# A change to a kernel

A Trainium2 kernel in raw Bass. Each change is traced through the code before it is run; then its result is given, and at the end why.

## The inputs

The reference program's inputs, by name, type and shape:

~~~text
x: float32 [32, 128, 2048]
cond_128: float32 [32, 128]
fside_S_0: float32 [128]
L0_cond_weight: float32 [128, 32, 9]
L0_cond_c_weight: float32 [128, 128]
L1_cond_W0: float32 [128, 128]
L1_cond_b0: float32 [128]
L1_cond_W1: float32 [128, 128]
L1_cond_b1: float32 [128]
L1_cond_W2: float32 [128, 8]
L1_cond_b2: float32 [8]
L1_cond_weight: float32 [8, 128, 128, 1]
L1_cond_bias_k: float32 [8, 128]
L2_cond_weight: float32 [128, 32, 9]
L2_cond_c_weight: float32 [128, 128]
L3_cond_W0: float32 [128, 128]
L3_cond_b0: float32 [128]
L3_cond_W1: float32 [128, 128]
L3_cond_b1: float32 [128]
L3_cond_W2: float32 [128, 8]
L3_cond_b2: float32 [8]
L3_cond_weight: float32 [8, 128, 128, 1]
L3_cond_bias_k: float32 [8, 128]
~~~

## The kernel

This version passes the check below. Lines that stand in the diff are not repeated here, as marked.

~~~python
from contextlib import ExitStack
# ... lines 2 to 10 stand in the diff
G = 4
CG = P // G
K = 9
PH = P // CG
N = L // PH
NE = 8
REACH = 3
# ... lines 18 to 23 stand in the diff
        def sb(name, shape, dt=F32):
            return ctx.enter_context(nc.sbuf_tensor(name, shape, dt))
        def sem(name):
            return ctx.enter_context(nc.semaphore(name))
        cond_t = sb("cond_t", [P, NB])
# ... lines 29 to 34 stand in the diff
        w2 = [sb(f"w2_{l}", [P, NE]) for l in range(2)]
        b0 = [sb(f"b0_{l}", [P, 1]) for l in range(2)]
# ... lines 37 to 42 stand in the diff
        top = [sb(f"top{l}", [NB, 1]) for l in range(2)]
        expo = [sb(f"expo{l}", [NB, NE]) for l in range(2)]
        total = [sb(f"total{l}", [NB, 1]) for l in range(2)]
        att = [sb(f"att{l}", [NB, NE]) for l in range(2)]
        att_diag = [sb(f"att_diag{l}", [NB, NB, NE]) for l in range(2)]
# ... lines 48 to 101 stand in the diff
            def load_x(b, s):
                sp.dma_start(x_in[s][:], t["x"][bass.ds(b, 1), :, :].rearrange("b c l -> (b c) l")
                             ).then_inc(x_loaded[s], 16)
            def move_x(i, s):
# ... lines 106 to 122 stand in the diff
                    for s in range(NS):
                        move_x(i + 1, s)
                for s in range(NS):
                    b = sample(i, s)
# ... lines 127 to 138 stand in the diff
            for s in range(NS):
# ... lines 140 to 155 stand in the diff
                half, n = NE // 2, 1
                while half:
                    pool.wait_ge(pool_step, done + n)
# ... lines 159 to 342 stand in the diff
    by_group = w.reshape(G, CG, CG, K)
    for p in range(PH):
        for q in range(PH):
            for m in range(REACH):
                tap = PH * (m - 1) + p - q + K // 2
                if 0 <= tap < K:
                    t[p, :, :, q, m, :] = by_group[:, :, :, tap].transpose(2, 0, 1)
    return t.reshape(P, G, PH, REACH, CG)
def kernel(**inputs):
    import numpy as np
    import concourse.bacc as bacc
    from concourse.bass_utils import run_bass_kernel_spmd
    a = {k: np.asarray(v) for k, v in inputs.items()}
    lay = {"x": a["x"], "cond_t": a["cond_128"].T, "fside": a["fside_S_0"].reshape(P, 1),
           "eye": np.eye(P, dtype=np.float32)}
# ... lines 358 to 369 stand in the diff
         for k, v in lay.items()}
    out = nc.dram_tensor("out", (NB, P, L), F32, kind="ExternalOutput").ap()
    build(nc, t, out)
    r = run_bass_kernel_spmd(nc, [{f"in_{k}": v for k, v in lay.items()}], core_ids=[0])
    return r.results[0]["out"]
~~~

## The check

Each version is built for the chip and then run in the instruction-level simulator with its race detector on. The run must end, and the outputs must be finite and agree with the reference within bounds. A version can fail by a data race, a semaphore race, a deadlock, NaN or inf, wrong values, a read of memory that it has not written, or a refusal by the build. The simulator fills memory that was never written with NaN and refuses most reads of bytes that still belong to an earlier tile.

## Change 1, to the kernel above

~~~diff
--- before.py
+++ after.py
@@ -2,9 +2,12 @@
 import concourse.bass as bass
 from concourse import mybir
 F32 = mybir.dt.float32
+F16 = mybir.dt.float16
+I32 = mybir.dt.int32
 ALU = mybir.AluOpType
 ACT = mybir.ActivationFunctionType
 AX = mybir.AxisListType
+MAX = bass.bass_isa.ReduceOp.max
 P = 128
 NB = 32
 L = 2048
@@ -18,6 +21,18 @@
 NS = 2
 PAIRS = NB // NS
 MOVES = PH * G
+HI, LO = 0, 1
+PASSES = ((HI, HI), (HI, LO), (LO, HI))
+EXPONENT = 0x7F800000
+VALUE_TOP = 2.0 ** 14
+WEIGHT_TOP = 2.0 ** 13
+TINY = 2.0 ** -60
+S_X, S_MIX0, S_CONV1, S_MIX1, S_OUT, S_MORE = 0, 1, 2, 3, 4, 5
+NSC = S_MORE + G - 1
+B_CONV = (0, 2)
+B_MIX0 = (1, 4, 5, 6)
+B_MIX1 = 3
+NBIAS = NSC - 1
 def build(nc, t, out):
     ctx = ExitStack()
     with ctx:
@@ -29,6 +44,7 @@
         eye = sb("eye_sb", [P, P])
         fside = sb("fside_sb", [P, 1])
         toep = [sb(f"toep{l}", [P, G, PH, REACH, CG]) for l in range(2)]
+        conv_rows = [sb(f"conv_rows{l}", [P, CG * K]) for l in range(2)]
         cw_t = [sb(f"cw_t{l}", [P, P]) for l in range(2)]
         w0 = [sb(f"w0_{l}", [P, P]) for l in range(2)]
         w1 = [sb(f"w1_{l}", [P, P]) for l in range(2)]
@@ -37,6 +53,7 @@
         b1 = [sb(f"b1_{l}", [P, 1]) for l in range(2)]
         b2 = [sb(f"b2_{l}", [NB, NE]) for l in range(2)]
         experts = [sb(f"experts{l}", [P, NE, P]) for l in range(2)]
+        expert_rows = sb("expert_rows", [P, NE, P])
         bias_k = [sb(f"bias_k{l}", [NE, P]) for l in range(2)]
         hid = [sb(f"hid{l}", [P, 2, NB]) for l in range(2)]
         logit = [sb(f"logit{l}", [NB, NE]) for l in range(2)]
@@ -48,54 +65,89 @@
         att_t = [sb(f"att_t{l}", [NE, NB]) for l in range(2)]
         ones = sb("ones", [NB, P])
         att_all = [sb(f"att_all{l}", [P, NB, NE]) for l in range(2)]
-        biases = sb("biases", [P, NB, 3 + G])
-        bias_now = [sb(f"bias_now{s}", [P, 3 + G]) for s in range(NS)]
+        eye_scaled = [sb(f"eye_scaled{l}", [P, P]) for l in range(2)]
+        toep_half = [sb(f"toep_half{l}", [P, 2, G, PH, REACH, CG], F16) for l in range(2)]
+        biases = sb("biases", [P, NB, NBIAS])
+        row_top = sb("row_top", [P, NE])
+        toep_max = sb("toep_max", [P, 2])
+        stats = sb("stats", [P, 9])
+        stats_all = sb("stats_all", [P, 9])
+        weight_scale = sb("weight_scale", [P, 4])
+        weight_undo = sb("weight_undo", [P, 4])
+        grow = sb("grow", [P, NSC])
+        shift = sb("shift", [P, NSC])
         x_in = [sb(f"x_in{s}", [P, L]) for s in range(NS)]
-        x_ph = [sb(f"x_ph{s}", [P, PH, N]) for s in range(NS)]
-        conv_in = [[sb(f"conv_in{l}_{s}", [P, G, N + 2]) for s in range(NS)] for l in range(2)]
-        mix_in = [[sb(f"mix_in{l}_{s}", [P, PH, N]) for s in range(NS)] for l in range(2)]
+        x_max = [sb(f"x_max{s}", [P, 1]) for s in range(NS)]
+        x_seen = [sb(f"x_seen{s}", [P, 1]) for s in range(NS)]
+        x_all = [sb(f"x_all{s}", [P, 1]) for s in range(NS)]
+        bound = [sb(f"bound{s}", [P, NSC]) for s in range(NS)]
+        power = [sb(f"power{s}", [P, NSC]) for s in range(NS)]
+        scale = [sb(f"scale{s}", [P, NSC]) for s in range(NS)]
+        factor = [sb(f"factor{s}", [P, 4]) for s in range(NS)]
+        affine_next = [sb(f"affine_next{s}", [P, 4 + NBIAS]) for s in range(NS)]
+        affine = [sb(f"affine{s}", [P, 4 + NBIAS]) for s in range(NS)]
+        x_ph = [sb(f"x_ph{s}", [P, 2, PH, N], F16) for s in range(NS)]
+        conv_in = [[sb(f"conv_in{l}_{s}", [P, 2, G, N + 2], F16) for s in range(NS)] for l in range(2)]
+        mix_in = [[sb(f"mix_in{l}_{s}", [P, 2, PH, N], F16) for s in range(NS)] for l in range(2)]
+        value = [sb(f"value{s}", [P, 4, N]) for s in range(NS)]
         y_out = [sb(f"y_out{s}", [P, L]) for s in range(NS)]
         prod = [sb(f"prod{l}", [P, NE, P]) for l in range(2)]
-        mat = [[sb(f"mat{l}_{s}", [P, P]) for s in range(NS)] for l in range(2)]
+        mat = [sb(f"mat{l}", [P, P]) for l in range(2)]
+        mat_half = [[sb(f"mat_half{l}_{s}", [P, 2, P], F16) for s in range(NS)] for l in range(2)]
         banks = [ctx.enter_context(nc.psum_tensor(f"bank{i}", [P, N], F32)) for i in range(8)]
-        loads = []
-        loads.append((cond_t, t["cond_t"]))
+        load_toep = [(toep[0], t["toep0"]), (eye, t["eye"])]
+        load_router = [(cond_t, t["cond_t"])]
         for l in range(2):
-            loads += [(w0[l], t[f"w0_{l}"]), (b0[l], t[f"b0_{l}"]), (w1[l], t[f"w1_{l}"]),
-                      (b1[l], t[f"b1_{l}"]), (w2[l], t[f"w2_{l}"]), (b2[l], t[f"b2_{l}"]),
-                      (bias_k[l], t[f"bias_k{l}"]), (cw_t[l], t[f"cw_t{l}"])]
-        loads += [(eye, t["eye"]), (fside, t["fside"])]
-        for l in range(2):
-            loads += [(toep[l], t[f"toep{l}"]), (experts[l], t[f"experts{l}"])]
-        ALL = 16 * len(loads)
-        consts = sem("consts")
+            load_router += [(w0[l], t[f"w0_{l}"]), (b0[l], t[f"b0_{l}"]), (w1[l], t[f"w1_{l}"]),
+                            (b1[l], t[f"b1_{l}"]), (w2[l], t[f"w2_{l}"]), (b2[l], t[f"b2_{l}"]),
+                            (bias_k[l], t[f"bias_k{l}"]), (cw_t[l], t[f"cw_t{l}"])]
+        load_router += [(fside, t["fside"])]
+        load_rest = [(experts[0], t["experts0"]), (toep[1], t["toep1"]), (experts[1], t["experts1"]),
+                     (conv_rows[0], t["conv_rows0"]), (conv_rows[1], t["conv_rows1"]),
+                     (expert_rows, t["expert_rows"])]
+        toep_loaded = sem("toep_loaded")
+        router_loaded = sem("router_loaded")
+        rest_loaded = sem("rest_loaded")
+        TOEP, ROUTER, REST = 16 * len(load_toep), 16 * len(load_router), 16 * len(load_rest)
         x_loaded = [sem(f"x_loaded{s}") for s in range(NS)]
+        x_max_ready = sem("x_max_ready")
+        x_all_ready = sem("x_all_ready")
+        x_scale_ready = sem("x_scale_ready")
+        x_high = sem("x_high")
         x_split = sem("x_split")
         x_moved = [sem(f"x_moved{s}") for s in range(NS)]
-        conv_done = [sem(f"conv_done{l}") for l in range(2)]
-        mix_done = [sem(f"mix_done{l}") for l in range(2)]
-        mix_in_ready = [sem(f"mix_in_ready{l}") for l in range(2)]
-        conv1_in_ready = sem("conv1_in_ready")
+        affine_ready = sem("affine_ready")
+        product = [sem(f"product{k}") for k in range(4)]
+        valued = [sem(f"valued{k}") for k in range(3)]
+        split = [sem(f"split{k}") for k in range(3)]
         y_ready = sem("y_ready")
         y_stored = [sem(f"y_stored{s}") for s in range(NS)]
         mat_ready = [sem(f"mat_ready{l}") for l in range(2)]
         pool_step = sem("pool_step")
         dve_step = sem("dve_step")
-        act_step = sem("act_step")
-        s_z = sem("mlp_product")
-        s_h = sem("hidden_ready")
-        s_att = sem("att_stage")
-        s_pe = sem("setup_product")
-        setup_dve = sem("setup_dve")
-        bias_ready = sem("bias_ready")
+        ones_ready = sem("ones_ready")
+        borders_zero = sem("borders_zero")
+        toep_max_ready = sem("toep_max_ready")
+        toep_max_all = sem("toep_max_all")
+        toep_ready = sem("toep_ready")
+        stats_ready = sem("stats_ready")
+        stats_reduced = sem("stats_reduced")
+        att_all_ready = sem("att_all_ready")
+        router_product = sem("router_product")
+        router_hidden = sem("router_hidden")
+        logit_ready = sem("logit_ready")
+        exp_ready = sem("exp_ready")
+        att_ready = sem("att_ready")
+        att_t_ready = sem("att_t_ready")
+        spread_product = sem("spread_product")
+        conv_bias_product = sem("conv_bias_product")
+        mix_bias_product = sem("mix_bias_product")
         def sample(i, s):
             return i * NS + s
-        def bias(s, col):
-            return bias_now[s][:, col:col + 1]
-        def each_pair(eng, body):
-            with eng.Fori(0, PAIRS - 1) as i:
-                body(i, False)
-            body(PAIRS - 1, True)
+        def repeats(i):
+            return not isinstance(i, int) or i > 0
+        def layer_input(k, s):
+            return conv_in[1][s][:, :, :, 1:N + 1] if k == 1 else mix_in[k // 2][s][:]
         block = ctx.enter_context(nc.Block())
         @block.sync
         def _(sp):
@@ -106,17 +158,17 @@
                 sp.wait_ge(x_split, sample(i, s) + 1)
                 for p in range(PH):
                     for g in range(G):
-                        sp.dma_start(conv_in[0][s][CG * p:CG * (p + 1), g, 1:N + 1],
-                                     x_ph[s][CG * g:CG * (g + 1), p, :]).then_inc(x_moved[s], 16)
+                        sp.dma_start(conv_in[0][s][CG * p:CG * (p + 1), :, g, 1:N + 1],
+                                     x_ph[s][CG * g:CG * (g + 1), :, p, :]).then_inc(x_moved[s], 16)
             for s in range(NS):
                 load_x(s, s)
-            for dst, src in loads:
-                sp.dma_start(dst[:], src).then_inc(consts, 16)
-            sp.wait_ge(setup_dve, 1)
+            for dst, src in load_toep:
+                sp.dma_start(dst[:], src).then_inc(toep_loaded, 16)
+            for dst, src in load_rest:
+                sp.dma_start(dst[:], src).then_inc(rest_loaded, 16)
+            sp.wait_ge(borders_zero, 1)
             for s in range(NS):
                 move_x(0, s)
-            for s in range(NS):
-                sp.wait_ge(x_split, s + 1)
                 load_x(NS + s, s)
             def pair(i, last):
                 if not last:
@@ -127,12 +179,9 @@
                     sp.wait_ge(y_ready, PH * (b + 1))
                     sp.dma_start(out[bass.ds(b, 1), :, :].rearrange("b c l -> (b c) l"), y_out[s][:]
                                  ).then_inc(y_stored[s], 16)
-            def body(i, last):
-                pair(i, last)
             with sp.Fori(0, PAIRS - 2) as i:
                 pair(i, False)
                 for s in range(NS):
-                    sp.wait_ge(x_split, sample(i + 1, s) + 1)
                     load_x(sample(i + 2, s), s)
             pair(PAIRS - 2, False)
             pair(PAIRS - 1, True)
@@ -140,16 +189,16 @@
                 sp.wait_ge(y_stored[s], 16 * PAIRS)
         @block.gpsimd
         def _(pool):
-            nc.gpsimd.memset(ones[:], 1.0).then_inc(pool_step, 1)
-            pool.wait_ge(s_att, 6)
-            pool.wait_ge(consts, ALL)
-            STEPS = 4
-            def mix_matrix(l, i, s, first):
-                b = sample(i, s)
-                done = (b * 2 + l) * STEPS + 1
-                if not first:
-                    pool.wait_ge(mix_done[l], PH * (b - NS + 1))
-                if s or not first:
+            SUMS = 5
+            def all_reduce(i, s):
+                b = sample(i, s)
+                pool.wait_ge(x_max_ready, b + 1)
+                nc.gpsimd.tensor_tensor(x_seen[s][:], x_max[s][:], x_max[s][:], ALU.add)
+                nc.gpsimd.partition_all_reduce(x_all[s][:], x_max[s][:], P, MAX).then_inc(x_all_ready, 1)
+            def mix_matrix(l, i, s):
+                b = sample(i, s)
+                done = (i * 2 * NS + l * NS + s) * SUMS
+                if s or repeats(i):
                     pool.wait_ge(mat_ready[l], b)
                 weight = att_all[l][:, bass.ds(b, 1), :].rearrange("p b k -> p (b k)").unsqueeze(2).broadcast_to([P, NE, P])
                 nc.gpsimd.tensor_tensor(prod[l][:], experts[l][:], weight, ALU.mult).then_inc(pool_step, 1)
@@ -159,184 +208,342 @@
                     nc.gpsimd.tensor_tensor(prod[l][:, 0:half, :], prod[l][:, 0:half, :],
                                             prod[l][:, half:2 * half, :], ALU.add).then_inc(pool_step, 1)
                     half, n = half // 2, n + 1
+                if repeats(i):
+                    pool.wait_ge(product[2 * l + 1], PH * (b - NS + 1))
                 pool.wait_ge(pool_step, done + n)
-                nc.gpsimd.tensor_tensor(mat[l][s][:], prod[l][:, 0, :], eye[:], ALU.add
+                nc.gpsimd.tensor_tensor(mat_half[l][s][:, HI, :], prod[l][:, 0, :], eye_scaled[l][:], ALU.add)
+                nc.gpsimd.tensor_tensor(mat[l][:], prod[l][:, 0, :], eye_scaled[l][:], ALU.add).then_inc(pool_step, 1)
+                pool.wait_ge(pool_step, done + n + 1)
+                nc.gpsimd.tensor_tensor(mat_half[l][s][:, LO, :], mat[l][:], mat_half[l][s][:, HI, :], ALU.subtract
                                         ).then_inc(mat_ready[l], 1)
-            for s in range(NS):
+            nc.gpsimd.memset(ones[:], 1.0).then_inc(ones_ready, 1)
+            all_reduce(0, 0)
+            pool.wait_ge(toep_max_ready, 1)
+            nc.gpsimd.partition_all_reduce(toep_max[:, 1:2], toep_max[:, 0:1], P, MAX).then_inc(toep_max_all, 1)
+            all_reduce(0, 1)
+            pool.wait_ge(stats_ready, 1)
+            nc.gpsimd.partition_all_reduce(stats_all[:], stats[:], P, MAX).then_inc(stats_reduced, 1)
+            pool.wait_ge(att_all_ready, 1)
+            for l in range(2):
+                for s in range(NS):
+                    mix_matrix(l, 0, s)
+            with pool.Fori(1, PAIRS) as i:
+                for s in range(NS):
+                    all_reduce(i, s)
                 for l in range(2):
-                    mix_matrix(l, 0, s, True)
-            with pool.Fori(1, PAIRS) as i:
-                for s in range(NS):
-                    for l in range(2):
-                        mix_matrix(l, i, s, False)
+                    for s in range(NS):
+                        mix_matrix(l, i, s)
         @block.scalar
         def _(act):
-            def split_x(i, s, earlier):
-                b = sample(i, s)
-                act.wait_ge(x_loaded[s], 16 * (i + 1))
-                if earlier:
+            def high_x(i, s):
+                b = sample(i, s)
+                act.wait_ge(x_scale_ready, b + 1)
+                if repeats(i):
                     act.wait_ge(x_moved[s], 16 * MOVES * i)
-                nc.scalar.activation(x_ph[s][:], x_in[s][:].rearrange("c (n p) -> c p n", p=PH),
-                                     ACT.Copy).then_inc(x_split, 1)
+                nc.scalar.activation(x_ph[s][:, HI, :, :], x_in[s][:].rearrange("c (n p) -> c p n", p=PH),
+                                     ACT.Identity, scale=scale[s][:, S_X:S_X + 1]).then_inc(x_high, 1)
+            def evacuate(k, i, s):
+                b = sample(i, s)
+                for q in range(4):
+                    act.wait_ge(product[k], 4 * b + q + 1)
+                    if k < 3:
+                        dst, done = value[s][:, q, :], valued[k]
+                    else:
+                        dst, done = y_out[s][:].rearrange("c (n p) -> c p n", p=PH)[:, q, :], y_ready
+                    col = 4 + (B_CONV[0], B_MIX0[q], B_CONV[1], B_MIX1)[k]
+                    nc.scalar.activation(dst, banks[4 * s + q][:], ACT.Identity, bias=affine[s][:, col:col + 1],
+                                         scale=affine[s][:, k:k + 1]).then_inc(done, 1)
+            for dst, src in load_router:
+                act.dma_start(dst[:], src).then_inc(router_loaded, 16)
+            act.wait_ge(router_loaded, ROUTER)
+            for l in range(2):
+                act.wait_ge(router_product, l + 1)
+                nc.scalar.activation(hid[l][:, 0, :], banks[4 + l][:, 0:NB], ACT.Gelu, bias=b0[l][:]).then_inc(router_hidden, 1)
+            for l in range(2):
+                act.wait_ge(router_product, l + 3)
+                nc.scalar.activation(hid[l][:, 1, :], banks[4 + l][:, NB:2 * NB], ACT.Gelu, bias=b1[l][:]).then_inc(router_hidden, 1)
             for s in range(NS):
-                split_x(0, s, False)
-            act.wait_ge(consts, ALL)
-            for l in range(2):
-                act.wait_ge(s_z, l + 1)
-                nc.scalar.activation(hid[l][:, 0, :], banks[l][:, 0:NB], ACT.Gelu, bias=b0[l][:]).then_inc(s_h, 1)
-            for l in range(2):
-                act.wait_ge(s_z, l + 3)
-                nc.scalar.activation(hid[l][:, 1, :], banks[l][:, NB:2 * NB], ACT.Gelu, bias=b1[l][:]).then_inc(s_h, 1)
-            for l in range(2):
-                act.wait_ge(s_att, l + 1)
-                nc.scalar.activation(expo[l][:], logit[l][:], ACT.Exp, accum_out=total[l][:]).then_inc(act_step, 1)
+                high_x(0, s)
+            for l in range(2):
+                act.wait_ge(logit_ready, l + 1)
+                nc.scalar.activation(expo[l][:], logit[l][:], ACT.Exp, accum_out=total[l][:]).then_inc(exp_ready, 1)
             def body(i, last):
-                act.wait_ge(bias_ready, sample(i, NS))
-                for l in range(2):
-                    for s in range(NS):
-                        b = sample(i, s)
-                        for q in range(PH):
-                            act.wait_ge(conv_done[l], PH * b + q + 1)
-                            nc.scalar.activation(mix_in[l][s][:, q, :], banks[PH * s + q][:], ACT.Identity,
-                                                 bias=bias(s, 0 if l == 0 else 1 + G)).then_inc(mix_in_ready[l], 1)
-                    if l == 0 and not last:
-                        for s in range(NS):
-                            split_x(i + 1, s, True)
-            act.wait_ge(setup_dve, 2)
-            each_pair(act, body)
+                act.wait_ge(affine_ready, sample(i, NS))
+                for s in range(NS):
+                    evacuate(0, i, s)
+                for s in range(NS):
+                    evacuate(1, i, s)
+                for s in range(NS):
+                    if not last:
+                        high_x(i + 1, s)
+                    evacuate(2, i, s)
+                for s in range(NS):
+                    if repeats(i):
+                        act.wait_ge(y_stored[s], 16 * i)
+                    evacuate(3, i, s)
+            body(0, False)
+            with act.Fori(1, PAIRS - 1) as i:
+                body(i, False)
+            body(PAIRS - 1, True)
         @block.vector
         def _(dve):
-            count = [0]
-            def step(ins):
-                count[0] += 1
+            before, made = [0], [0]
+            PER_TURN = 3 * NS * 4 + NS * 2 + NS * 5
+            def step(ins, i=0):
+                made[0] += 1
                 ins.then_inc(dve_step, 1)
-                dve.wait_ge(dve_step, count[0])
-            for l in range(2):
-                for s in range(NS):
-                    nc.vector.memset(conv_in[l][s][:, :, 0:1], 0.0)
-                    last = nc.vector.memset(conv_in[l][s][:, :, N + 1:N + 2], 0.0)
-            last.then_inc(setup_dve, 1)
-            dve.wait_ge(consts, ALL)
-            for l in range(2):
+                dve.wait_ge(dve_step, before[0] + made[0] + PER_TURN * i)
+            def largest_x(i, s):
+                dve.wait_ge(x_loaded[s], 16 * (i + 1))
+                nc.vector.tensor_reduce(x_max[s][:], x_in[s][:], AX.X, ALU.max, apply_absolute_value=True
+                                        ).then_inc(x_max_ready, 1)
+            def scale_x(i, s, turn):
+                dve.wait_ge(x_all_ready, sample(i, s) + 1)
+                step(nc.vector.tensor_scalar(bound[s][:, S_X:S_X + 1], x_all[s][:], 1 / VALUE_TOP, TINY, ALU.mult, ALU.max), turn)
+                step(nc.vector.tensor_scalar(power[s][:, S_X:S_X + 1].bitcast(I32), bound[s][:, S_X:S_X + 1].bitcast(I32),
+                                             EXPONENT, None, ALU.bitwise_and), turn)
+                nc.vector.reciprocal(scale[s][:, S_X:S_X + 1], power[s][:, S_X:S_X + 1]).then_inc(x_scale_ready, 1)
+            def low_x(i, s):
+                dve.wait_ge(x_high, sample(i, s) + 1)
+                nc.vector.scalar_tensor_tensor(x_ph[s][:, LO, :, :], x_in[s][:].rearrange("c (n p) -> c p n", p=PH),
+                                               scale[s][:, S_X:S_X + 1], x_ph[s][:, HI, :, :], ALU.mult, ALU.subtract
+                                               ).then_inc(x_split, 1)
+            def scale_values(i, s, turn):
+                b = sample(i, s)
+                rest = slice(S_X + 1, NSC)
+                step(nc.vector.scalar_tensor_tensor(bound[s][:, rest], grow[:, rest], bound[s][:, S_X:S_X + 1],
+                                                    shift[:, rest], ALU.mult, ALU.add), turn)
+                step(nc.vector.tensor_scalar(power[s][:, rest].bitcast(I32), bound[s][:, rest].bitcast(I32), EXPONENT,
+                                             None, ALU.bitwise_and), turn)
+                step(nc.vector.reciprocal(scale[s][:, rest], power[s][:, rest]), turn)
+                step(nc.vector.tensor_tensor(factor[s][:], power[s][:, 0:4], weight_undo[:], ALU.mult), turn)
+                nc.vector.tensor_tensor(affine_next[s][:, 0:4], scale[s][:, 1:5], factor[s][:], ALU.mult)
+                step(nc.vector.tensor_tensor(affine_next[s][:, 4:4 + NBIAS], scale[s][:, rest],
+                                             biases[:, bass.ds(b, 1), :].rearrange("p b c -> p (b c)"), ALU.mult), turn)
+            def halve(k, i, s):
+                b = sample(i, s)
+                for q in range(4):
+                    dve.wait_ge(valued[k], 4 * b + q + 1)
+                    step(nc.vector.tensor_copy(layer_input(k, s)[:, HI, q, :], value[s][:, q, :]), i)
+                    nc.vector.tensor_tensor(layer_input(k, s)[:, LO, q, :], value[s][:, q, :],
+                                            layer_input(k, s)[:, HI, q, :], ALU.subtract).then_inc(split[k], 1)
+            def halve_toep(l):
+                high, low = (toep_half[l][:, h].rearrange("p g q m c -> p (g q m c)") for h in (HI, LO))
+                whole = toep[l][:].rearrange("p g q m c -> p (g q m c)")
+                by = weight_scale[:, 2 * l:2 * l + 1]
+                step(nc.vector.tensor_scalar(high, whole, by, None, ALU.mult))
+                nc.vector.scalar_tensor_tensor(low, whole, by, high, ALU.mult, ALU.subtract).then_inc(toep_ready, 1)
+            def add_residual(l):
                 for g in range(G):
                     own = toep[l][:, g, :, 1, :]
-                    step(nc.vector.tensor_tensor(own, own, eye[:].rearrange("p (q i) -> p q i", q=PH), ALU.add))
-            for l in range(2):
-                dve.wait_ge(s_z, l + 5)
-                step(nc.vector.tensor_tensor(logit[l][:], banks[l][0:NB, 128:128 + NE], b2[l][:], ALU.add))
+                    ins = nc.vector.tensor_tensor(own, own, eye[:].rearrange("p (q i) -> p q i", q=PH), ALU.add)
+                step(ins)
+            for l in range(2):
+                for s in range(NS):
+                    nc.vector.memset(conv_in[l][s][:, :, :, 0:1], 0.0)
+                    last = nc.vector.memset(conv_in[l][s][:, :, :, N + 1:N + 2], 0.0)
+            last.then_inc(borders_zero, 1)
+            largest_x(0, 0)
+            dve.wait_ge(toep_loaded, TOEP)
+            add_residual(0)
+            nc.vector.tensor_reduce(toep_max[:, 0:1], toep[0][:].rearrange("p g q m c -> p (g q m c)"), AX.X, ALU.max,
+                                    apply_absolute_value=True).then_inc(toep_max_ready, 1)
+            scale_x(0, 0, 0)
+            dve.wait_ge(toep_max_all, 1)
+            step(nc.vector.tensor_scalar(toep_max[:, 1:2], toep_max[:, 1:2], 1.0, 1 / WEIGHT_TOP, ALU.add, ALU.mult))
+            step(nc.vector.tensor_scalar(weight_undo[:, 0:1].bitcast(I32), toep_max[:, 1:2].bitcast(I32), EXPONENT, None,
+                                         ALU.bitwise_and))
+            step(nc.vector.reciprocal(weight_scale[:, 0:1], weight_undo[:, 0:1]))
+            halve_toep(0)
+            low_x(0, 0)
+            largest_x(0, 1)
+            dve.wait_ge(router_loaded, ROUTER)
+            for l in range(2):
+                dve.wait_ge(router_product, l + 5)
+                step(nc.vector.tensor_tensor(logit[l][:], banks[4 + l][0:NB, 128:128 + NE], b2[l][:], ALU.add))
                 step(nc.vector.tensor_reduce(top[l][:], logit[l][:], AX.X, ALU.max))
-                nc.vector.tensor_scalar(logit[l][:], logit[l][:], top[l][:], None, ALU.subtract).then_inc(s_att, 1)
-            for l in range(2):
-                dve.wait_ge(act_step, l + 1)
+                nc.vector.tensor_scalar(logit[l][:], logit[l][:], top[l][:], None, ALU.subtract).then_inc(logit_ready, 1)
+            scale_x(0, 1, 0)
+            low_x(0, 1)
+            for l in range(2):
+                dve.wait_ge(exp_ready, l + 1)
                 step(nc.vector.reciprocal(total[l][:], total[l][:]))
                 step(nc.vector.tensor_scalar(att[l][:], expo[l][:], total[l][:], None, ALU.mult))
                 nc.vector.tensor_tensor(att_diag[l][:], eye[0:NB, 0:NB].unsqueeze(2).broadcast_to([NB, NB, NE]),
-                                        att[l][:].unsqueeze(1).broadcast_to([NB, NB, NE]), ALU.mult).then_inc(s_att, 1)
-            for l in range(2):
-                dve.wait_ge(s_pe, l + 1)
-                nc.vector.tensor_copy(att_t[l][:], banks[2 + l][0:NE, 0:NB])
-                nc.vector.tensor_copy(att_all[l][:], banks[4 + l][:, 0:NB * NE].rearrange("p (b k) -> p b k", k=NE)
-                                      ).then_inc(s_att, 1)
-            dve.wait_ge(s_pe, 3)
-            for l, col in ((0, 0), (1, 1 + G)):
-                nc.vector.tensor_scalar(biases[:, :, col], banks[6][:, NB * l:NB * (l + 1)], fside[:], None, ALU.add)
-            dve.wait_ge(s_pe, 4)
-            nc.vector.tensor_copy(biases[:, :, 1:1 + G],
-                                  banks[7][:, 0:G * NB].rearrange("p (g b) -> p b g", g=G))
-            nc.vector.tensor_copy(biases[:, :, 2 + G], banks[7][:, G * NB:(G + 1) * NB]).then_inc(setup_dve, 1)
-            dve.wait_ge(setup_dve, 2)
+                                        att[l][:].unsqueeze(1).broadcast_to([NB, NB, NE]), ALU.mult).then_inc(att_ready, 1)
+            dve.wait_ge(rest_loaded, REST)
+            add_residual(1)
+            for col, a in ((0, experts[0][:].rearrange("p k o -> p (k o)")),
+                           (1, toep[1][:].rearrange("p g q m c -> p (g q m c)")),
+                           (2, experts[1][:].rearrange("p k o -> p (k o)"))):
+                nc.vector.tensor_reduce(stats[:, col:col + 1], a, AX.X, ALU.max, apply_absolute_value=True)
+            for col, a in ((3, conv_rows[0]), (5, conv_rows[1])):
+                nc.vector.tensor_reduce(stats[:, col:col + 1], a[:], AX.X, ALU.add, apply_absolute_value=True)
+            step(nc.vector.tensor_reduce(row_top[:], expert_rows[:], AX.X, ALU.add, apply_absolute_value=True))
+            nc.vector.tensor_reduce(stats[:, 4:5], row_top[:], AX.X, ALU.max)
+            dve.wait_ge(conv_bias_product, 1)
+            for l in range(2):
+                nc.vector.tensor_scalar(biases[:, :, B_CONV[l]], banks[6][:, NB * l:NB * (l + 1)], fside[:], None, ALU.add)
+            for l in range(2):
+                dve.wait_ge(spread_product, l + 1)
+                nc.vector.tensor_copy(att_t[l][:], banks[4 + l][0:NE, 160:160 + NB]).then_inc(att_t_ready, 1)
+            dve.wait_ge(mix_bias_product, 1)
+            for h in range(G):
+                nc.vector.tensor_copy(biases[:, :, B_MIX0[h]], banks[7][:, NB * h:NB * (h + 1)])
+            step(nc.vector.tensor_copy(biases[:, :, B_MIX1], banks[7][:, G * NB:(G + 1) * NB]))
+            for col, b in ((6, B_CONV[0]), (8, B_CONV[1])):
+                nc.vector.tensor_reduce(stats[:, col:col + 1], biases[:, :, b], AX.X, ALU.max, apply_absolute_value=True)
+            nc.vector.tensor_reduce(stats[:, 7:8], banks[7][:, 0:G * NB], AX.X, ALU.max, apply_absolute_value=True
+                                    ).then_inc(stats_ready, 1)
+            dve.wait_ge(stats_reduced, 1)
+            step(nc.vector.tensor_scalar(stats_all[:, 0:6], stats_all[:, 0:6], 1.0, None, ALU.add))
+            nc.vector.tensor_scalar(stats_all[:, 6:9], stats_all[:, 6:9], 1 / VALUE_TOP, None, ALU.mult)
+            step(nc.vector.tensor_scalar(stats_all[:, 0:3], stats_all[:, 0:3], 1 / WEIGHT_TOP, None, ALU.mult))
+            step(nc.vector.tensor_scalar(weight_undo[:, 1:4].bitcast(I32), stats_all[:, 0:3].bitcast(I32), EXPONENT, None,
+                                         ALU.bitwise_and))
+            step(nc.vector.reciprocal(weight_scale[:, 1:4], weight_undo[:, 1:4]))
+            for l in range(2):
+                by = weight_scale[:, 2 * l + 1:2 * l + 2]
+                nc.vector.tensor_scalar(eye_scaled[l][:], eye[:], by, None, ALU.mult)
+                last = nc.vector.tensor_scalar(att_all[l][:], banks[4 + l][:, 256:512].rearrange("p (b k) -> p b k", k=NE),
+                                               by, None, ALU.mult)
+            last.then_inc(att_all_ready, 1)
+            row0, row1, row2 = (stats_all[:, c:c + 1] for c in (3, 4, 5))
+            more = slice(S_MORE, NSC)
+            nc.vector.memset(grow[:, S_OUT:S_OUT + 1], 0.0)
+            nc.vector.memset(shift[:, S_OUT:S_OUT + 1], 1.0)
+            nc.vector.tensor_copy(grow[:, S_MIX0:S_MIX0 + 1], row0)
+            nc.vector.tensor_copy(shift[:, S_MIX0:S_MIX0 + 1], stats_all[:, 6:7])
+            nc.vector.tensor_tensor(grow[:, S_CONV1:S_CONV1 + 1], row0, row1, ALU.mult)
+            step(nc.vector.tensor_scalar(shift[:, S_CONV1:S_CONV1 + 1], stats_all[:, 6:7], row1, stats_all[:, 7:8],
+                                         ALU.mult, ALU.add))
+            nc.vector.tensor_tensor(grow[:, S_MIX1:S_MIX1 + 1], grow[:, S_CONV1:S_CONV1 + 1], row2, ALU.mult)
+            nc.vector.tensor_scalar(shift[:, S_MIX1:S_MIX1 + 1], shift[:, S_CONV1:S_CONV1 + 1], row2, stats_all[:, 8:9],
+                                    ALU.mult, ALU.add)
+            for a in (grow, shift):
+                last = nc.vector.tensor_copy(a[:, more], a[:, S_CONV1:S_CONV1 + 1].broadcast_to([P, G - 1]))
+            step(last)
+            for s in range(NS):
+                scale_values(0, s, 0)
+            halve_toep(1)
+            before[0], made[0] = made[0], 0
             def body(i, last):
-                if not isinstance(i, int):
-                    dve.wait_ge(y_ready, PH * sample(i, 0))
-                for s in range(NS):
-                    nc.vector.tensor_copy(bias_now[s][:], biases[:, bass.ds(sample(i, s), 1), :].rearrange(
-                        "p b c -> p (b c)")).then_inc(bias_ready, 1)
-                dve.wait_ge(bias_ready, sample(i, NS))
-                for s in range(NS):
-                    b = sample(i, s)
-                    for h in range(G):
-                        dve.wait_ge(mix_done[0], G * b + h + 1)
-                        nc.vector.tensor_scalar(conv_in[1][s][:, h, 1:N + 1], banks[PH * s + h][:],
-                                                bias(s, 1 + h), None, ALU.add).then_inc(conv1_in_ready, 1)
-                for s in range(NS):
-                    b = sample(i, s)
-                    dve.wait_ge(y_stored[s], 16 * i) if not isinstance(i, int) or i else None
-                    for q in range(PH):
-                        dve.wait_ge(mix_done[1], PH * b + q + 1)
-                        nc.vector.tensor_scalar(y_out[s][:].rearrange("c (n p) -> c p n", p=PH)[:, q, :],
-                                                banks[PH * s + q][:], bias(s, 2 + G), None, ALU.add
-                                                ).then_inc(y_ready, 1)
+                made[0] = 0
+                if repeats(i):
+                    dve.wait_ge(y_ready, 4 * sample(i, 0))
+                for s in range(NS):
+                    nc.vector.tensor_copy(affine[s][:], affine_next[s][:]).then_inc(affine_ready, 1)
+                for s in range(NS):
+                    halve(0, i, s)
+                if not last:
+                    for s in range(NS):
+                        largest_x(i + 1, s)
+                for s in range(NS):
+                    halve(1, i, s)
+                if not last:
+                    for s in range(NS):
+                        scale_x(i + 1, s, i)
+                for s in range(NS):
+                    halve(2, i, s)
+                    if not last:
+                        low_x(i + 1, s)
+                if not last:
+                    for s in range(NS):
+                        scale_values(i + 1, s, i)
+                    assert made[0] == PER_TURN
             body(0, False)
-            with dve.Fori(1, PAIRS) as i:
+            with dve.Fori(1, PAIRS - 1) as i:
                 body(i, False)
+            body(PAIRS - 1, True)
         @block.tensor
         def _(pe):
-            pe.wait_ge(consts, ALL)
-            for l in range(2):
-                nc.tensor.matmul(banks[l][:, 0:NB], w0[l][:], cond_t[:], start=True, stop=True).then_inc(s_z, 1)
-            for l in range(2):
-                pe.wait_ge(s_h, l + 1)
-                nc.tensor.matmul(banks[l][:, NB:2 * NB], w1[l][:], hid[l][:, 0, :], start=True, stop=True).then_inc(s_z, 1)
-            for l in range(2):
-                pe.wait_ge(s_h, l + 3)
-                nc.tensor.matmul(banks[l][0:NB, 128:128 + NE], hid[l][:, 1, :], w2[l][:], start=True, stop=True).then_inc(s_z, 1)
-            pe.wait_ge(pool_step, 1)
-            for l in range(2):
-                pe.wait_ge(s_att, l + 3)
-                nc.tensor.matmul(banks[2 + l][0:NE, 0:NB], att[l][:], eye[0:NB, 0:NB], start=True, stop=True)
-                nc.tensor.matmul(banks[4 + l][:, 0:NB * NE], ones[:], att_diag[l][:].rearrange("p b k -> p (b k)"),
-                                 start=True, stop=True).then_inc(s_pe, 1)
+            def conv_bank(l, s, q):
+                bank = banks[4 * s + q]
+                n = 0
+                for m in range(REACH):
+                    for w, x in PASSES:
+                        for g in range(G):
+                            last = nc.tensor.matmul(bank[CG * g:CG * (g + 1), :], toep_half[l][:, w, g, q, m, :],
+                                                    conv_in[l][s][:, x, g, m:m + N], start=n == 0,
+                                                    stop=n == REACH * len(PASSES) - 1, tile_position=(0, CG * g))
+                        n += 1
+                last.then_inc(product[2 * l], 1)
+            def conv(l, i, s):
+                b = sample(i, s)
+                if l == 0:
+                    pe.wait_ge(x_moved[s], 16 * MOVES * (i + 1))
+                else:
+                    pe.wait_ge(split[1], 4 * (b + 1))
+                for q in range(PH):
+                    if l == 0 and repeats(i):
+                        pe.wait_ge(y_ready, 4 * (b - NS) + q + 1)
+                    conv_bank(l, s, q)
+            def mix(l, i, s):
+                b = sample(i, s)
+                pe.wait_ge(mat_ready[l], b + 1)
+                pe.wait_ge(split[2 * l], 4 * (b + 1))
+                for h in range(G):
+                    bank = banks[4 * s + h]
+                    for n, (w, x) in enumerate(PASSES):
+                        flags = dict(start=n == 0, stop=n == len(PASSES) - 1)
+                        if l == 0:
+                            for p in range(PH):
+                                last = nc.tensor.matmul(bank[CG * p:CG * (p + 1), :],
+                                                        mat_half[0][s][:, w, CG * h:CG * (h + 1)],
+                                                        mix_in[0][s][:, x, p, :], tile_position=(0, CG * p), **flags)
+                        else:
+                            last = nc.tensor.matmul(bank[:], mat_half[1][s][:, w, :], mix_in[1][s][:, x, h, :], **flags)
+                    last.then_inc(product[2 * l + 1], 1)
+            pe.wait_ge(router_loaded, ROUTER)
+            for l in range(2):
+                nc.tensor.matmul(banks[4 + l][:, 0:NB], w0[l][:], cond_t[:], start=True, stop=True).then_inc(router_product, 1)
             for l in range(2):
                 last = nc.tensor.matmul(banks[6][:, NB * l:NB * (l + 1)], cw_t[l][:], cond_t[:], start=True, stop=True)
-            last.then_inc(s_pe, 1)
-            pe.wait_ge(s_att, 6)
+            last.then_inc(conv_bias_product, 1)
+            for l in range(2):
+                pe.wait_ge(router_hidden, l + 1)
+                nc.tensor.matmul(banks[4 + l][:, NB:2 * NB], w1[l][:], hid[l][:, 0, :], start=True, stop=True
+                                 ).then_inc(router_product, 1)
+            for l in range(2):
+                pe.wait_ge(router_hidden, l + 3)
+                nc.tensor.matmul(banks[4 + l][0:NB, 128:128 + NE], hid[l][:, 1, :], w2[l][:], start=True, stop=True
+                                 ).then_inc(router_product, 1)
+            pe.wait_ge(borders_zero, 1)
+            pe.wait_ge(toep_ready, 1)
+            pe.wait_ge(x_moved[0], 16 * MOVES)
+            conv_bank(0, 0, 0)
+            pe.wait_ge(toep_loaded, TOEP)
+            pe.wait_ge(ones_ready, 1)
+            for l in range(2):
+                pe.wait_ge(att_ready, l + 1)
+                nc.tensor.matmul(banks[4 + l][0:NE, 160:160 + NB], att[l][:], eye[0:NB, 0:NB], start=True, stop=True)
+                nc.tensor.matmul(banks[4 + l][:, 256:512], ones[:], att_diag[l][:].rearrange("p b k -> p (b k)"),
+                                 start=True, stop=True).then_inc(spread_product, 1)
+            conv_bank(0, 0, 1)
+            conv_bank(0, 0, 2)
+            pe.wait_ge(att_t_ready, 2)
             for h in range(G):
                 for p in range(PH):
                     nc.tensor.matmul(banks[7][CG * p:CG * (p + 1), NB * h:NB * (h + 1)],
                                      bias_k[0][:, CG * h:CG * (h + 1)], att_t[0][:], start=True, stop=True,
                                      tile_position=(0, CG * p))
             nc.tensor.matmul(banks[7][:, G * NB:(G + 1) * NB], bias_k[1][:], att_t[1][:], start=True, stop=True
-                             ).then_inc(s_pe, 1)
-            pe.wait_ge(setup_dve, 2)
-            def conv(l, i, s, earlier):
-                b = sample(i, s)
-                if l == 0:
-                    pe.wait_ge(x_moved[s], 16 * MOVES * (i + 1))
-                else:
-                    pe.wait_ge(conv1_in_ready, G * (b + 1))
-                for q in range(PH):
-                    bank = banks[PH * s + q]
-                    if l == 0 and earlier:
-                        pe.wait_ge(y_ready, PH * (b - NS) + q + 1)
-                    for m in range(REACH):
-                        for g in range(G):
-                            last = nc.tensor.matmul(bank[CG * g:CG * (g + 1), :], toep[l][:, g, q, m, :],
-                                                    conv_in[l][s][:, g, m:m + N], start=m == 0, stop=m == REACH - 1,
-                                                    tile_position=(0, CG * g))
-                    last.then_inc(conv_done[l], 1)
-            def mix(l, i, s):
-                b = sample(i, s)
-                pe.wait_ge(mat_ready[l], b + 1)
-                pe.wait_ge(mix_in_ready[l], PH * (b + 1))
-                for h in range(G):
-                    bank = banks[PH * s + h]
-                    if l == 0:
-                        for p in range(PH):
-                            last = nc.tensor.matmul(bank[CG * p:CG * (p + 1), :], mat[0][s][:, CG * h:CG * (h + 1)],
-                                                    mix_in[0][s][:, p, :], start=True, stop=True,
-                                                    tile_position=(0, CG * p))
-                    else:
-                        last = nc.tensor.matmul(bank[:], mat[1][s][:], mix_in[1][s][:, h, :], start=True, stop=True)
-                    last.then_inc(mix_done[l], 1)
-            def body(i, earlier):
+                             ).then_inc(mix_bias_product, 1)
+            conv_bank(0, 0, 3)
+            pe.wait_ge(att_all_ready, 1)
+            conv(0, 0, 1)
+            def body(i, first):
                 for l in range(2):
-                    for s in range(NS):
-                        conv(l, i, s, earlier)
+                    if l or not first:
+                        if l:
+                            pe.wait_ge(toep_ready, 2)
+                        for s in range(NS):
+                            conv(l, i, s)
                     for s in range(NS):
                         mix(l, i, s)
-            body(0, False)
+            body(0, True)
             with pe.Fori(1, PAIRS) as i:
-                body(i, True)
+                body(i, False)
 def toeplitz(w):
     import numpy as np
     t = np.zeros((PH, CG, G, PH, REACH, CG), w.dtype)
@@ -358,12 +565,14 @@
     for l in range(2):
         conv, mix = f"L{2 * l}_cond_", f"L{2 * l + 1}_cond_"
         lay[f"toep{l}"] = toeplitz(a[conv + "weight"])
+        lay[f"conv_rows{l}"] = a[conv + "weight"].reshape(P, CG * K)
         lay[f"cw_t{l}"] = a[conv + "c_weight"].T
         lay[f"w0_{l}"], lay[f"w1_{l}"], lay[f"w2_{l}"] = a[mix + "W0"], a[mix + "W1"], a[mix + "W2"]
         lay[f"b0_{l}"], lay[f"b1_{l}"] = a[mix + "b0"].reshape(P, 1), a[mix + "b1"].reshape(P, 1)
         lay[f"b2_{l}"] = np.broadcast_to(a[mix + "b2"], (NB, NE))
         lay[f"experts{l}"] = a[mix + "weight"][..., 0].transpose(2, 0, 1)
         lay[f"bias_k{l}"] = a[mix + "bias_k"]
+    lay["expert_rows"] = a["L1_cond_weight"][..., 0].transpose(1, 0, 2)
     lay = {k: np.ascontiguousarray(v) for k, v in lay.items()}
     nc = bacc.Bacc("TRN2", target_bir_lowering=False, num_devices=1)
     t = {k: nc.dram_tensor(f"in_{k}", v.shape, mybir.dt.from_np(v.dtype), kind="ExternalInput").ap()
~~~

### Trace

1. Inventory.
   - Constants: F16, I32, MAX, PASSES, scale columns (NSC = 5+3 = 8, NBIAS = 7), B_CONV, B_MIX0, B_MIX1.
   - Buffers: new conv_rows, expert_rows, eye_scaled, toep_half, stats, scale, affine and value tiles. x_ph, conv_in and mix_in become fp16 with a HI/LO axis. mat is now one per layer, and mat_half is added.
   - Semaphores: consts becomes toep_loaded, router_loaded and rest_loaded. There are new product[4], valued[3], split[3] and many setup ones.
   - sync: split loads, moves carrying both halves, load_x straight after move_x.
   - gpsimd: all_reduce, and mix_matrix with SUMS = 5.
   - scalar: router loads, high_x, and evacuation of all four products.
   - vector: scales, halving, setup statistics, last pair peeled off.
   - tensor: conv_bank with nine passes, setup interleaved with conv 0. Host: two more layouts.

2. Space. The large terms in bytes per partition are toep 12288, toep_half 12288, experts and expert_rows 12288, x_in 16384, x_ph 2·8192, conv_in 4·8224 = 32896, mix_in 32768, value 16384, y_out 16384, prod 8192. The rest (router weights, att tiles, mat, mat_half, conv_rows, biases) is about 17 to 19 KB. The sum is near 195 KB, about 190 KiB. The Trainium skill's SBUF page gives about 208 KiB usable, so space is not the fault.

3. Does the gpsimd count hold? Per matrix there is one multiply, adds at half = 4, 2, 1, and one add into mat: 5 increments. `done = (i * 2 * NS + l * NS + s) * SUMS` gives 0, 5, 10, 15 for i=0 in the issued order l0s0, l0s1, l1s0, l1s1, and 20 at i=1. After the loop n=4, so the waits are done+4 and done+5. The GPSIMD page warns about reads across Q7 cores; these elementwise steps stay in one partition, and each read of fresh bytes waits. HI is issued before mat on the same cores, and LO waits for mat.

4. Reuse in mix_matrix. `pool.wait_ge(mat_ready[l], b)` orders prod[l] and mat[l] after the previous LO. mat_half[l][s] waits `product[2 * l + 1] >= PH * (b - NS + 1)`: b=2 needs 4, which is the whole of sample 0; b=31 needs 120, samples 0 to 29. That closes it.

5. The vector step count. PER_TURN = 24+4+10 = 38. halve makes 4 steps for each of six calls (24), scale_x 2 for each of two (4), scale_values 5 for each of two (10). Body 0 waits before+1 onward, i=1 starts at before+39, and i=15 at before+571 with made reset. The last body only lacks later steps. Setup keeps before = 0 until `before[0], made[0] = made[0], 0`.

6. Are same-engine reads of fresh results stale? In scale_x the reciprocal is not stepped, but low_x waits x_high, which ACT raises only after x_scale_ready. In scale_values bound, power, scale and factor are each stepped. The first affine_next write is followed by a stepped one. halve steps HI before LO reads it. row_top, biases and grow/shift are followed by a step before their readers; `shift[:, S_CONV1]` is stepped before MIX1 reads it.

7. Can the x tiles be overwritten early? load_x(2+s, s) follows move_x(0, s), which waited x_split s+1. low_x raises that after x_high, so both readers of x_in are done, and largest_x came before them. The loop i=0..13 loads samples 4 to 31. conv_in[0][s] is rewritten by move_x(i+1, s), gated by low_x(i+1, s), which sits after halve(2, i, s) and so after product[2] and conv 0 of that pair. x_ph HI waits x_moved at 256·i, with i the new pair: all moves of the old one. x_max and x_all are reused only after scale_x has waited x_all_ready.

8. PSUM in setup. Banks 4 and 5: Gelu reads finish (router_hidden) before each next PE write; the logit read ends before att_ready, which gates the spread matmuls. The copies of att_t and att_all end before att_all_ready, which gates `conv(0, 0, 1)` on banks 4 to 7. Bank 6 is read after conv_bias_product, and bank 7 after mix_bias_product; both reads precede stats_ready. Banks 0 to 3 carry conv_bank(0,0,q) alone. No pair of engines shares a bank unordered.

9. PSUM in the loop. mix(0) rewrites bank 4s+h after split[0] reaches 4(b+1), so all four evacuations are over; conv(1) waits split[1], mix(1) waits split[2]. conv(0) waits `y_ready >= 4 * (b - NS) + q + 1`, the exact bank's evacuation. Within conv_bank, start is set only at n=0 on each 32-row quadrant, n runs 0..8, and the four g write different quadrants. The PSUM page clears bits per bank × quadrant, so no group disturbs another.

10. Could value or y_out race? value[s] for k+1 is written after product[k+1], which needs split[k], meaning both DVE reads are done. At the next pair, product[3] already implies split[2]. y_out waits y_stored 16·i. affine is overwritten after y_ready 8i, so all earlier ACT reads are done.

11. Deadlock in setup. DVE low_x(0,0) needs x_high 1; ACT reaches it after router_product 4, which needs only the Gelu replies. PE's third router matmul precedes its wait on x_moved, so the logits follow. ACT high_x(0,1) needs x_scale_ready 2, raised after the logits; gpsimd all_reduce(0,1) needs largest_x(0,1), issued before them. Then exp, att_ready, spread, att_t_ready, mix_bias, stats, att_all_ready run forward. No cycle appears.

12. Deadlock in a middle turn, i=5. ACT high_x(6,0) needs scale_x(6,0), after halve(1,5,both), whose values ACT already wrote. scale_x needs gpsimd all_reduce(6,·), after mix matrices 5, which need product[3] of pair 4 only. low_x(6,0) follows halve(2,5,0), and its high_x was issued before evacuate(2,5,0). SP moves, stores, then loads pair 7; largest_x(7) comes in turn 6. Progress holds.

13. Values. affine[k] = scale[k+1]·power[k]·weight_undo[k] undoes the input and weight scale. Weight order is toep0, experts0, toep1, experts1, and stats columns 0, 1, 2 match indices 1, 2, 3. Bias columns 0..6 meet scales 1..7: conv0/MIX0, mix0 h0/CONV1, conv1/MIX1, mix1/OUT=1, the rest equal CONV1. Masking the exponent rounds down by under 2, so data stay at or below 2^15 and weights at or below 2^14, inside fp16. Row sums include the residual through +1. Three passes drop only LO·LO, around 2^-22.

14. Operand legality. GpSimd touches no PSUM; ACT and DVE only read PSUM in this code. The bitwise mask runs on int32 views, and the vector operands page says a bit-mode immediate is a raw pattern. The Trainium skill does not say how partition_all_reduce is called. x_seen is written and never read, which is harmless. ones, eye and the borders are waited on by PE; experts reach gpsimd through rest_loaded and att_all_ready.

15. Weighing. No ordering, count or value fault was found. The riskiest new access is the move into conv_in[0][s] for the next pair while conv 0 may read it; low_x placed after halve(2, i, s), with `sp.wait_ge(x_split, sample(i, s) + 1)`, closes it. What remains is builder acceptance of the reduce and mask calls. The forecast is a pass.

Verdict before the run: it passes the check (chance of passing: 85 in 100).

### Result

The version passed the check.

## Why change 1 passed

A near version deadlocked:

~~~text
DeadlockException: Deadlock detected!
simulate(): machine quiescent with 33 timeline(s) still parked — deadlock:
  core 0 I-111: parked on SemWait { wait: SyncWait { sync_type: semaphore, id: 109, ant_name: Some("x_split"), wait_mode: sem_ge_reg, wait_value: None, wait_reg: Some("SP_tmp_108") }, receive_overhead_ns: 0 }
  core 0 I-1792: parked on SemWait { wait: SyncWait { sync_type: semaphore, id: 126, ant_name: Some("mat_ready0"), wait_mode: sem_ge_imm, wait_value: Some(2), wait_reg: None }, receive_overhead_ns: 12 }
[cut]
~~~

From that version to this one:

~~~diff
--- before.py
+++ after.py
@@ -198,5 +198,5 @@
             def mix_matrix(l, i, s):
                 b = sample(i, s)
-                done = (b * 2 + l) * SUMS
+                done = (i * 2 * NS + l * NS + s) * SUMS
                 if s or repeats(i):
                     pool.wait_ge(mat_ready[l], b)
~~~

The delicate place is the Pool count. The first call order is l0s0, l0s1, l1s0, l1s1, and each `mix_matrix` raises `pool_step` SUMS = 5 times: one multiply, three adds, one add into `mat`. The base must therefore follow issue order. `done = (i * 2 * NS + l * NS + s) * SUMS` gives 0, 5, 10, 15, then 20 at i=1.

The near version had `done = (b * 2 + l) * SUMS`, which numbers layers inside samples. For l=0, s=1, b is 1 and the base is 10. The first halving add then waits for 11, while only 5 + 1 = 6 increments can have been made. Pool stops, so the second `mat_ready[0]` increment never comes. The message shows exactly that: a wait on `mat_ready0` with value 2, which is PE's `pe.wait_ge(mat_ready[l], b + 1)` at b=1. The parked `x_split` wait on SP is likely the `move_x` of the next pair: `low_x` follows `halve(2, i, s)`, which needs products that PE no longer makes. The Pool wait itself is not among the printed lines.

The old base would also give 5 for l1s0, where 10 increments already stand, so its waits would be too weak (not run). The deciding rule, that a wait must not ask for more than the increments that can be issued before it, comes from the code; the message confirms it.

On a chip. No chip run of this version is shown, and a pass in the simulator leaves that open.

The trace in hindsight. The forecast was right. Step 3 decided it: its bases 0, 5, 10, 15 and 20 recount correctly, and they are what the near version got wrong.

Step 5 is false in "the last body only lacks later steps": the last body also skips the 4 steps of `scale_x`, which stand before `halve(2, i, s)`. The count still holds, since `made[0]` skips them too.

Step 12 is false in "need product[3] of pair 4 only": the layer 0 matrices wait for `product[1]` of pair 4 through `product[2 * l + 1]`.

The result settles, for the build and the simulator, the call of `partition_all_reduce` and the masks left open in steps 14 and 15. No step rested on left-out lines.

To carry over. When calls that share one counting semaphore are issued in a given nest order, recompute each call's base from that order for the first trip, and compare the first wait with the increments already issued.
